# A change to a kernel

A Trainium2 kernel in Tile for eight cores. Each change is traced through the code before it is run; then its result is given, and at the end why.

## The inputs

From the reference program:

~~~python
kernel_name = 'mk_macaron_d1_jaxref_r4_7f045b'
~~~

The reference program's inputs, by name, type and shape, before any split over the cores:

~~~text
L0_attn_hidden: bfloat16 [8, 1024, 256]
L0_attn_Wk: bfloat16 [64, 256]
L0_attn_Wv: bfloat16 [64, 256]
L0_attn_Wq: bfloat16 [64, 256]
L0_attn_Wo: bfloat16 [256, 64]
L0_attn_ckw: bfloat16 [64, 4]
L0_attn_ckb: bfloat16 [64]
L0_attn_cvw: bfloat16 [64, 4]
L0_attn_cvb: bfloat16 [64]
L0_attn_cqw: bfloat16 [64, 4]
L0_attn_cqb: bfloat16 [64]
L0_attn_mW1: bfloat16 [64, 64]
L0_attn_mW2: bfloat16 [64, 64]
L0_attn_aW: bfloat16 [64, 256]
L0_attn_ab: bfloat16 [64]
L0_attn_eW: bfloat16 [64, 256]
L0_attn_eb: bfloat16 [64]
L0_attn_tW: bfloat16 [64, 256]
L0_attn_tb: bfloat16 [64]
L0_attn_norm_g: bfloat16 [256]
L0_attn_gW: bfloat16 [256, 256]
L0_attn_gb: bfloat16 [256]
L0_ffn_gate_w: bfloat16 [256, 8]
L0_ffn_w1: bfloat16 [8, 256, 1024]
L0_ffn_w2: bfloat16 [8, 1024, 256]
~~~

## The kernel

This version passes the check below. Parts that the changes do not touch are left out, as marked.

~~~python
import numpy as np
import ml_dtypes
from concourse import mybir
import concourse.bass as bass
G = [list(range(8))]
bf = mybir.dt.bfloat16
f32 = mybir.dt.float32
hf = mybir.dt.float16
i32 = mybir.dt.int32
ALU = mybir.AluOpType
ACT = mybir.ActivationFunctionType
AX = mybir.AxisListType
CAP = 320
SLOTS = 384
def input_shard_spec():
    return {
        "L0_ffn_w1": (("core_a", "core_b", "hbm"), None, None),
        "L0_ffn_w2": (("core_a", "core_b", "hbm"), None, None),
    }
def _consts():
    p = np.arange(128)[:, None]
    m = np.arange(128)[None, :]
    parts_b, parts_f, parts_h, parts_w = {}, {}, {}, {}
    parts_b["ident"] = (p == m)
    parts_h["ident"] = (p == m)
    parts_w["ith"] = np.repeat(np.repeat(16.0 * np.arange(21), 64)[None, :], 128, 0)
    parts_w["itl"] = np.repeat(np.repeat(1.0 * np.arange(16), 64)[None, :], 128, 0)
    parts_w["itT"] = np.repeat(np.arange(64)[None, :], 128, 0)
    parts_w["itJ"] = np.repeat((np.arange(64) % 8 * 8 + np.arange(64) // 8)[None, :], 128, 0)
# ... lines 30 to 35 stand in the diff
        for q in range(128):
            if 128 * c + q < 320:
                selc[(128 * c + q + 1) // 16, c, q] = 1
    parts_b["mtr"] = np.concatenate([m[:, :64] == p % 64, m[:, :64] + 64 == p], 1)
    parts_b["eye2"] = m % 64 == p
    s4 = np.zeros((128, 384))
    m4 = np.zeros((128, 4, 32))
    for a in range(4):
        s4[a:84:4] = selc.reshape(128, 384)[0:21]
        m4[a:84:4, a] = 1
    parts_b["selc"] = s4
    parts_b["m4"] = m4.reshape(128, 128)
    parts_h["la"] = np.repeat((p < 64) / -576.0, 128, 1)
    parts_h["le"] = np.repeat((p >= 64) / 64.0, 128, 1)
    parts_h["maskab"] = (m[:, :64] == p % 64)
    parts_h["maske"] = (m[:, :64] + 64 == p)
    parts_h["negi"] = -1.0 * (p == m[:, :64] + 64)
# ... lines 53 to 59 stand in the diff
    parts_f["top1"] = (p < 64)
    parts_f["one64"] = np.ones((128, 64))
    def pack(parts):
        off, cols, o = {}, [], 0
        for k, v in parts.items():
            v = np.asarray(v, dtype=np.float32)
            off[k] = (o, v.shape[1])
            o += v.shape[1]
            cols.append(v)
        return np.concatenate(cols, 1), off
    b, bo = pack(parts_b)
    f, fo = pack(parts_f)
    h, ho = pack(parts_h)
    w, wo = pack(parts_w)
    core = np.zeros((8, 128, 1), np.float32)
    for c in range(8):
        core[c, :, 0] = 8 - c
    return b.astype(ml_dtypes.bfloat16), bo, f, fo, core, h.astype(np.float16), ho, w.astype(ml_dtypes.bfloat16), wo
def kernel(tc, ins, outs):
    nc = tc.nc
    V, S, P, T = nc.vector, nc.scalar, nc.gpsimd, nc.tensor
    cbn, bo, cfn, fo, coren, chn, ho, cwn, wo = _consts()
    I = {k[3:]: v for k, v in ins.items()}
    hid = I["attn_hidden"]
    out = outs[0]
    pid = nc.partition_id()
    with tc.sbuf_pool(name="cst", bufs=1) as cp, tc.sbuf_pool(name="wrk", bufs=2) as wp, \
            tc.sbuf_pool(name="sm", bufs=2) as sp, \
            tc.tile_pool(name="dr", bufs=1, space=bass.MemoryType.DRAM) as dp, \
            tc.psum_pool(name="ps", bufs=2) as pp:
        def ps(shape, tag, dt=f32):
            return pp.tile(shape, dt, name=tag, tag=tag, bufs={"ph": 1, "pe": 2, "pu": 1, "po": 1, "pO": 1, "pp": 2}[tag])
# ... lines 92 to 101 left out
        for h in range(2):
            nc.sync.dma_start(out=xb[:, h * 4:h * 4 + 4], in_=hid[bass.ds(pid, 1)].rearrange("o (j p) d -> p (o j) d", p=128)[:, h * 4:h * 4 + 4])
        nc.scalar.dma_start(out=cbt[:], in_=nc.inline_tensor(cbn, name="cb")[:, :])
        nc.scalar.dma_start(out=gw[:], in_=I["ffn_gate_w"].rearrange("(k p) e -> p k e", p=128))
        nc.scalar.dma_start(out=cft[:], in_=nc.inline_tensor(cfn, name="cf")[:, :])
# ... lines 107 to 112 left out
        def cb(k):
            o, n = bo[k]
            return cbt[:, o:o + n]
        def cf(k):
            o, n = fo[k]
            return cft[:, o:o + n]
# ... lines 119 to 121 left out
        ident = cb("ident")
        idh = ch("ident")
        wraw = cp.tile([128, 4, 256], bf, name="wraw")
        cw = cp.tile([128, 4], bf, name="cw")
        cwq = cp.tile([64, 4], bf, name="cwq")
        gWr = cp.tile([128, 2, 256], bf, name="gWr")
        Wor = cp.tile([128, 2, 64], bf, name="Wor")
        ngc = cp.tile([128, 2], bf, name="ngc")
        gbr = cp.tile([1, 2, 256], bf, name="gbr")
        mw = cp.tile([64, 2, 64], bf, name="mw")
        w1t = cp.tile([128, 2, 1024], bf, name="w1t")
        w2t = cp.tile([128, 8, 256], bf, name="w2t")
        bb = cp.tile([128, 4], bf, name="bb")
        P.memset(bb[:], 0.0)
        P.dma_start(out=cw[0:64, :], in_=I["attn_ckw"][:, :])
        P.dma_start(out=cw[64:128, :], in_=I["attn_cvw"][:, :])
        P.dma_start(out=cwq[:], in_=I["attn_cqw"][:, :])
        P.dma_start(out=ngc[:], in_=I["attn_norm_g"].rearrange("(k p) -> p k", p=128))
        nc.sync.dma_start(out=wraw[0:64, 0, :], in_=I["attn_Wk"][:, :])
        nc.sync.dma_start(out=wraw[64:128, 0, :], in_=I["attn_Wv"][:, :])
        nc.sync.dma_start(out=wraw[0:64, 1, :], in_=I["attn_Wq"][:, :])
        nc.sync.dma_start(out=cwt[:], in_=nc.inline_tensor(cwn, name="cw_")[:, :])
        nc.sync.dma_start(out=wraw[0:64, 2, :], in_=I["attn_aW"][:, :])
        nc.sync.dma_start(out=wraw[64:128, 2, :], in_=I["attn_eW"][:, :])
        nc.sync.dma_start(out=wraw[0:64, 3, :], in_=I["attn_tW"][:, :])
        nc.sync.dma_start(out=gWr[:], in_=I["attn_gW"].rearrange("(k p) d -> p k d", p=128))
# ... lines 148 to 165 stand in the diff
        def warm(n, tag="pO"):
            t = ps([128, 512], tag)
            for _ in range(n):
                T.matmul(t[:], zz[:, 0:128], zz[:], start=True, stop=True)
        g24 = cp.tile([128, 2, 3, 8], bf, name="g24")
        res = {}
        def router():
            pg = ps([128, 8], "pe")
            for k in range(2):
                T.matmul(pg[:], cb("ones"), gw[:, k, :], start=(k == 0), stop=(k == 1))
            gc = cp.tile([128, 2, 8], f32, name="gc")
            for k in range(2):
                V.scalar_tensor_tensor(out=gc[:, k], in0=pg[:], scalar=-1.0 / 256, in1=gw[:, k], op0=ALU.mult, op1=ALU.add)
            for i in range(3):
                V.tensor_copy(g24[:, :, i, :], gc[:])
                if i < 2:
                    V.tensor_tensor(gc[:], gc[:], g24[:, :, i, :], op=ALU.subtract)
        def argmax(pl, n, evl, tag):
            v = sp.tile([128, n, 8], f32, name="rv" + tag)
            mx = sp.tile([128, n], f32, name="rmx" + tag)
            V.tensor_reduce(v[:], pl.rearrange("p n (s e) -> p n e s", s=3), axis=AX.X, op=ALU.add)
            V.tensor_reduce(mx[:], v[:], axis=AX.X, op=ALU.max)
            V.tensor_tensor(v[:], v[:], mx[:].unsqueeze(2).to_broadcast([128, n, 8]), op=ALU.is_equal)
            V.tensor_tensor(v[:], v[:], cf("it8").unsqueeze(1).to_broadcast([128, n, 8]), op=ALU.mult)
            V.tensor_reduce(evl, v[:], axis=AX.X, op=ALU.max)
        def route_all(evl):
            xT = cp.tile([128, 8, 2, 128], bf, name="rxTa")
            pl = ps([128, 8, 24], "po")
            for q in range(4):
                pt = ps([128, 2, 2, 128], ("pp", "pp", "pu", "ph")[q], bf)
                for j in range(2):
                    for k in range(2):
                        T.transpose(pt[:, j, k, :], xb[:, q * 2 + j, k * 128:(k + 1) * 128], ident)
                if q % 2:
                    V.tensor_copy(xT[:, q * 2:q * 2 + 2], pt[:])
                else:
                    S.copy(xT[:, q * 2:q * 2 + 2], pt[:])
            for q in (0, 2, 1, 3):
                for j in (q * 2, q * 2 + 1):
                    for k in range(2):
                        T.matmul(pl[:, j, :], xT[:, j, k, :], g24[:, k].rearrange("p s e -> p (s e)"), start=(k == 0), stop=(k == 1))
            argmax(pl[:], 8, evl, "a")
# ... lines 208 to 231 stand in the diff
                T.transpose(pt[:, k, 0:128], wraw[:, 2, d], ident)
                T.transpose(pt[:, k, 128:192], wraw[0:64, 3, d], ident[0:64, 0:64])
            S.copy(WT[:, :, 8:10, :].rearrange("p k a n -> p k (a n)")[:, :, 0:192], pt[:])
            gWT = cp.tile([128, 2, 256], hf, name="gWT")
            pt = ps([128, 2, 2, 128], "pp")
            for k in range(2):
                for o in range(2):
                    T.matmul(pt[:, k, o, :], gWr[:, o, k * 128:(k + 1) * 128], dn[:, o, :], start=True, stop=True)
            S.copy(gWT[:], pt[:].rearrange("p k o m -> p k (o m)"))
            gbn = cp.tile([1, 256], hf, name="gbn")
            V.tensor_tensor(gbn[:], gbr[:, 0, :], gbr[:, 1, :], op=ALU.mult)
            WoT = cp.tile([64, 256], hf, name="WoT")
            pt = ps([64, 2, 128], "pe", bf)
            for k in range(2):
                T.transpose(pt[:, k, :], Wor[:, k, :], ident)
            S.copy(WoT[:], pt[:].rearrange("p k m -> p (k m)"))
            st = cp.tile([128, 192], f32, name="st0")
            V.memset(st[:], 0.0)
            pt = ps([64, 2, 64], "pe", bf)
            T.transpose(pt[:, 0, :], mw[:, 0, :], ident[0:64, 0:64])
            T.transpose(pt[:, 1, :], mw[:, 1, :], ident[0:64, 0:64])
            V.tensor_copy(st[0:64, 0:64], pt[:, 0, :])
            V.tensor_copy(st[0:64, 64:128], pt[:, 1, :])
            V.tensor_copy(st[0:64, 128:192], mw[:, 1, :])
            stb = cp.tile([128, 128], hf, name="stb0")
            V.tensor_copy(stb[:], st[:, 64:192])
            stD = cp.tile([128, 2, 64], hf, name="stD0")
            V.tensor_copy(stD[:], st[:, 0:64].unsqueeze(1).to_broadcast([128, 2, 64]))
            base = cp.tile([64, 2, 64], hf, name="base0")
            V.tensor_copy(base[:], st[0:64, 0:64].unsqueeze(1).to_broadcast([64, 2, 64]))
            w2i = [cp.tile([128, 2, 64], hf, name=f"w2i{i}") for i in range(2)]
            for i in range(2):
                V.tensor_copy(w2i[i][64:128], ch("negi")[64:128, :].unsqueeze(1).to_broadcast([64, 2, 64]))
            V.tensor_copy(w2i[0][0:64], st[0:64, 64:128].unsqueeze(1).to_broadcast([64, 2, 64]))
            res.update(WT=WT, gWT=gWT, gbn=gbn, WoT=WoT, st=st, stb=stb, stD=stD, base=base, w2i=w2i, bbf=bbf)
        shared = {"incl": incl}
        def mt(shape, dt, name):
            if name not in shared:
                shared[name] = cp.tile(shape, dt, name=name)
            return shared[name]
        def moe(evl, rows, tag, final, mid, first=lambda: None):
            eva = mt([128, 64], f32, "eva")
            with tc.collective(replica_groups=G, shared_outs=[eva[:]], sems=1) as cc:
                inc = cc.remote_dma_broadcast_einops(eva[:].rearrange("p (r f) -> p r f", r=8), evl[:], remote_sem=cc.sems[0], repeat="R p f -> S p R f")
                cc.wait_inc(cc.sems[0], inc, acquire=[eva[:]])
            first()
            mk = mt([128, 64], bf, "mk")
            V.tensor_scalar(mk[:], eva[:], crt[:, 0:1], None, op0=ALU.is_equal)
# ... lines 280 to 298 stand in the diff
            ith = cw_("ith").rearrange("p (a t) -> p a t", a=21)
            itl = cw_("itl").rearrange("p (a t) -> p a t", a=16)
            itT = cw_("itJ" if final else "itT")
            plist = ps([84, 4, 32], "pu")
            oll = ohl[:].rearrange("p a l t -> p t (a l)")
            for h in range(2):
                sl = slice(h * 32, h * 32 + 32)
                V.tensor_tensor(olo[:, :, sl], lob[:, sl].unsqueeze(1).to_broadcast([128, 16, 32]), itl[:, :, sl], op=ALU.is_equal)
                S.activation(ohl[:, 0, :, sl], olo[:, :, sl], ACT.Copy, scale=cf("pcol"))
                V.tensor_tensor(ohh[:, h * 8:h * 8 + 8], hib[:, sl].rearrange("p (g a) -> p g a", a=4).unsqueeze(2).to_broadcast([128, 8, 21, 4]), ith[:, :, 0:4].unsqueeze(1).to_broadcast([128, 8, 21, 4]), op=ALU.is_equal)
                V.tensor_tensor(ohl[:, 1, :, sl], olo[:, :, sl], itT[:, sl].unsqueeze(1).to_broadcast([128, 16, 32]), op=ALU.mult)
                for t in range(h * 32, h * 32 + 32, 4):
                    T.matmul(plist[:], ohh[:, t // 4].rearrange("p v a -> p (v a)"), oll[:, t:t + 4, :], start=(t == 0), stop=(t == 60))
            lst = mt([84, 4, 32], bf, "lst")
            V.tensor_tensor(lst[:], plist[:], cb("m4")[0:84].rearrange("p (a n) -> p a n", a=4), op=ALU.mult)
            pidx = ps([128, 3, 2, 16], "pe")
            sel = cb("selc").rearrange("p (c q) -> p c q", c=3)
            for c in range(3):
                for a in range(4):
                    T.matmul(pidx[:, c].rearrange("p a b -> p (a b)"), sel[0:84, c, :], lst[:, a, :], start=(a == 0), stop=(a == 3))
            im = mt([128, 6, 16], f32, "im")
            V.tensor_tensor(im[:], pidx[:].rearrange("p c a b -> p (c a) b"), cf("lom").rearrange("p (c b) -> p c b", b=16), op=ALU.mult)
            ir = mt([128, 3, 2], f32, "ir")
            V.tensor_reduce(ir[:].rearrange("p c a -> p (c a)"), im[:], axis=AX.X, op=ALU.add)
            gi = mt([128, 3], i32, "gi")
            V.scalar_tensor_tensor(out=gi[:], in0=ir[:, :, 1], scalar=128.0, in1=ir[:, :, 0], op0=ALU.mult, op1=ALU.add)
            xg = mt([128, 3, 256], bf, "xg")
# ... lines 326 to 332 stand in the diff
            exs = mt([128, 8, 8], f32, "exs")
            evs = mt([128, 8], f32, "evs")
            own = bass.ds(pid * 8, 8)
            w = {}
            def row_a():
                V.tensor_tensor(oh8[:], eva[:].unsqueeze(1).to_broadcast([128, 8, 64]), cf("it8").unsqueeze(2).to_broadcast([128, 8, 64]), op=ALU.is_equal)
                w["pt8"] = ps([128, 8, 64], "ph")
                T.matmul(w["pt8"][:].rearrange("p e t -> p (e t)"), cb("ones"), oh8[:].rearrange("p e t -> p (e t)"), start=True, stop=True)
            def row_b():
                pt8 = w["pt8"]
                V.tensor_tensor_scan(out=in8[:].rearrange("p e t -> p (e t)"), data0=cw_("rst"), data1=pt8[:].rearrange("p e t -> p (e t)"), initial=0.0, op0=ALU.mult, op1=ALU.add)
                V.tensor_copy(evs[:], eva[:, own])
                V.tensor_copy(ohs[:], oh8[:, :, own])
                V.tensor_copy(exs[:], pt8[:, :, own])
                V.tensor_tensor(exs[:], in8[:, :, own], exs[:], op=ALU.subtract)
            def row_c():
                w["pp8"] = ps([128, 8, 8], "ph")
                T.matmul(w["pp8"][:].rearrange("p e t -> p (e t)"), cb("tri"), ohs[:].rearrange("p e t -> p (e t)"), start=True, stop=True)
            def row_d():
                V.tensor_tensor(exs[:], exs[:], w["pp8"][:], op=ALU.add)
                V.tensor_tensor(exs[:], exs[:], ohs[:], op=ALU.mult)
                pos = mt([128, 8], f32, "pos")
                V.tensor_reduce(pos[:], exs[:].rearrange("p e t -> p t e"), axis=AX.X, op=ALU.add)
                ta = mt([128, 8], f32, "ta")
                tb = mt([128, 8], f32, "tb")
                V.tensor_scalar(ta[:], pos[:], 128.5, 896.0, op0=ALU.is_gt, op1=ALU.mult)
                V.tensor_scalar(tb[:], pos[:], 256.5, 896.0, op0=ALU.is_gt, op1=ALU.mult)
                V.tensor_tensor(ta[:], ta[:], tb[:], op=ALU.add)
                V.tensor_scalar(tb[:], pos[:], CAP + 0.5, 1.0e6, op0=ALU.is_gt, op1=ALU.mult)
                V.tensor_tensor(ta[:], ta[:], tb[:], op=ALU.add)
                V.scalar_tensor_tensor(out=ta[:], in0=evs[:], scalar=-128.0, in1=ta[:], op0=ALU.mult, op1=ALU.add)
                w["ri"] = mt([128, 8], i32, "ri")
                V.scalar_tensor_tensor(out=w["ri"][:], in0=ta[:], scalar=1023.0, in1=pos[:], op0=ALU.add, op1=ALU.add)
            def slot_rows():
                ti = mt([128, 3], i32, "ti")
                tj = mt([128, 3], i32, "tj")
                V.tensor_copy(ti[:], ir[:, :, 1])
                V.tensor_scalar(tj[:], ti[:], 7, 3, op0=ALU.bitwise_and, op1=ALU.logical_shift_left)
                V.tensor_scalar(ti[:], ti[:], 3, None, op0=ALU.arith_shift_right)
                V.tensor_tensor(ti[:], ti[:], tj[:], op=ALU.add)
                V.scalar_tensor_tensor(out=ir[:, :, 0], in0=ti[:], scalar=128.0, in1=ir[:, :, 0], op0=ALU.mult, op1=ALU.add)
                V.tensor_scalar(ir[:, :, 1], cf("posc"), incl[:, 64:65], 1.0e6, op0=ALU.is_gt, op1=ALU.mult)
                V.tensor_tensor(sgi[:], ir[:, :, 0], ir[:, :, 1], op=ALU.add)
            N = (128, 128, 64)
            mv = mt([128, 3, 2], f32, "fmv")
            rs = mt([128, 3], f32, "frs")
            xn = mt([128, 3, 256], hf, "fxn")
            new = "fxnT" not in shared
            xnT = mt([128, 3, 2, 128], hf, "fxnT")
            if new:
                P.memset(xnT[:, 2, :, 64:128], 0.0)
            hT = mt([128, 3, 8, 128], hf, "fhT")
            y = mt([128, 3, 256], bf if final else hf, "fz" if final else "fy")
            pl = ps([128, 3, 8], "po")
            pts = [None] * 3
            sgi = mt([128, 3], i32, "sgi")
            def norm(c):
# ... lines 390 to 393 left out
                S.activation(rs[0:n, c:c + 1], mv[0:n, c, 1:2], ACT.Ln, bias=cf("eps")[0:n])
                S.activation(rs[0:n, c:c + 1], rs[0:n, c:c + 1], ACT.Exp, scale=-0.5)
            def scale(c):
                n = N[c]
                V.tensor_scalar(xn[0:n, c], xg[0:n, c, :], mv[0:n, c, 0:1], rs[0:n, c:c + 1], op0=ALU.subtract, op1=ALU.mult)
            def trans(c):
# ... lines 400 to 403 left out
                S.copy(xnT[:, c, :, 0:n], pts[c][:, :, 0:n])
            def up(c):
                n = N[c]
                for f4 in range(2):
                    ph = ps([128, 4, 128], "pp")
                    for f in range(4):
                        for k in range(2):
                            T.matmul(ph[:, f, 0:n], w1t[:, k, (f4 * 4 + f) * 128:(f4 * 4 + f + 1) * 128], xnT[:, c, k, 0:n], start=(k == 0), stop=(k == 1))
                    if f4:
                        S.activation(hT[:, c, 4:8, 0:n], ph[:, :, 0:n], ACT.Relu)
                    else:
                        V.tensor_scalar(hT[:, c, 0:4, 0:n], ph[:, :, 0:n], 0.0, None, op0=ALU.max)
            nm = mt([128, 3], f32, "fnm")
            ex = mt([128, 3, 8], f32, "fex")
            sm = mt([128, 3], f32, "fsm")
            gp = mt([128, 3], f32, "fgp")
# ... lines 420 to 423 left out
            def prob():
                V.tensor_reduce(nm[:], pl[:], axis=AX.X, op=ALU.max)
                V.tensor_tensor(ex[:], pl[:], nm[:].unsqueeze(2).to_broadcast([128, 3, 8]), op=ALU.subtract)
                S.activation(ex[:], ex[:], ACT.Exp)
            def prob2():
                V.tensor_reduce(sm[:], ex[:], axis=AX.X, op=ALU.add)
                V.tensor_scalar(sm[:], sm[:], 2.0, None, op0=ALU.mult)
                V.reciprocal(gp[:], sm[:])
            def down(c):
                n = N[c]
                py = ps([128, 256], "pu")
                for f in range(8):
                    T.matmul(py[0:n], hT[:, c, f, 0:n], w2t[:, f, :], start=(f == 0), stop=(f == 7))
                if final:
                    V.scalar_tensor_tensor(out=y[0:n, c], in0=py[0:n], scalar=gp[0:n, c:c + 1], in1=xg[0:n, c, :], op0=ALU.mult, op1=ALU.add)
                else:
                    V.tensor_scalar(y[0:n, c], py[0:n], gp[0:n, c:c + 1], None, op0=ALU.mult)
            def ffn(send, wm):
                norm(0)
                norm(1)
                scale(0)
                trans(0)
                norm(2)
                scale(1)
                trans(1)
                up(0)
                scale(2)
                trans(2)
                logit()
                prob()
                up(1)
# ... lines 455 to 466 stand in the diff
                if not final:
                    row_c()
                down(2)
                send(2)
# ... lines 471 to 478 stand in the diff
                    def send(c):
                        incs.append(cc.remote_dma_broadcast_einops(ya[c, :, 0:N[c], :], y[0:N[c], c], remote_sem=cc.sems[c], repeat="R p f -> S R p f"))
                    ffn(send, 30)
                    for c in range(3):
                        cc.wait_inc(cc.sems[c], incs[c], acquire=[ya[:]])
                return ya[:].rearrange("c r p d -> (c r p) d"), w["ri"]
            za = cp.tile([128, 2, 8, 256], bf, name="za")
            zb = cp.tile([128, 4, 256], bf, name="zb")
            ra = cp.tile([128, 8, 2], i32, name="ra")
            rb = cp.tile([128, 4], i32, name="rb")
            orow = out.rearrange("b s d -> (b s) d")
            with tc.collective(replica_groups=G, shared_outs=[za[:], zb[:], ra[:], rb[:]], sems=5, stream="out") as cc:
                incs = []
                def send(c):
                    if c == 0:
                        incs.append(cc.remote_dma_broadcast_einops(ra[:], sgi[:, 0:2], remote_sem=cc.sems[3], repeat="R p f -> S p R f"))
                        incs.append(cc.remote_dma_broadcast_einops(rb[:].unsqueeze(2), sgi[0:64, 2:3], remote_sem=cc.sems[4], repeat="R (a p) f -> S (R p) a f", sizes={"p": 16}))
                    if c < 2:
                        incs.append(cc.remote_dma_broadcast_einops(za[:, c], y[:, c], remote_sem=cc.sems[c], repeat="R p f -> S p R f"))
                    else:
                        incs.append(cc.remote_dma_broadcast_einops(zb[:], y[0:64, c], remote_sem=cc.sems[c], repeat="R (a p) f -> S (R p) a f", sizes={"p": 16}))
                ffn(send, 0)
                cc.wait_inc(cc.sems[3], incs[0], acquire=[ra[:]])
                cc.wait_inc(cc.sems[4], incs[1], acquire=[rb[:]])
                for c in range(3):
                    cc.wait_inc(cc.sems[c], incs[2 + c], acquire=[za[:, c]] if c < 2 else [zb[:]])
                    for e in range(8 if c < 2 else 4):
                        idx = ra[:, e, c:c + 1] if c < 2 else rb[:, e:e + 1]
                        src = za[:, c, e, :] if c < 2 else zb[:, e, :]
                        put = P.indirect_dma_start(out=orow, out_offset=bass.IndirectOffsetOnAxis(ap=idx, axis=0), in_=src, in_offset=None, oob_is_err=False)
                        tc.declare_no_dep(put.ins, group="rows", reason="every token has one expert and one slot: the scatters write different rows")
                        tc.add_to_no_dep_group("rows", put.ins)
        def fetch(yrows, ri, j, k):
            P.indirect_dma_start(out=ygz[k][:], out_offset=None, in_=yrows, in_offset=bass.IndirectOffsetOnAxis(ap=ri[:, j:j + 1], axis=0), oob_is_err=False)
            return ygz[k]
        ev1 = cp.tile([128, 8], f32, name="ev1")
        with tc.manual_schedule(engines={EN.PE, EN.Activation, EN.DVE, EN.Pool}):
            warm(7)
            router()
# ... lines 518 to 524 stand in the diff
        V.memset(hT_[:, :, 0:4], 0.0)
        kT = cp.tile([64, 8, 128], hf, name="kT")
        av = cp.tile([128, 8, 128], hf, name="av")
        qT = cp.tile([64, 8, 128], hf, name="qT")
        qq = cp.tile([128, 8, 128], f32, name="qq")
        qAB = cp.tile([128, 8, 128], hf, name="qAB")
        kCD = cp.tile([128, 8, 2, 64], hf, name="kCD")
        kt = cp.tile([128, 8, 64], hf, name="kt")
        k2 = cp.tile([128, 8], f32, name="k2")
        Gs = cp.tile([128, 8, 128], hf, name="Gs")
        M1 = cp.tile([128, 8, 128], hf, name="M1")
        gate = cp.tile([128, 8, 256], hf, name="gate")
        ABD = cp.tile([128, 8, 2, 128], f32, name="ABD")
        CD = cp.tile([128, 8, 2, 128], f32, name="CD")
        P.memset(ABD[0:64, :, 1, :], 0.0)
        zer = cp.tile([128, 128], f32, name="zer")
        V.memset(zer[:], 0.0)
        nth = cp.tile([128, 8], f32, name="nth")
# ... lines 543 to 547 left out
        def ln_a(j):
            c = C[j]
            V.tensor_tensor(x1[:, j, :], xb[:, j, :], ygz[j][:], op=ALU.add)
# ... lines 551 to 555 left out
            S.activation(c["rs"][:], c["mv"][:, 1:2], ACT.Ln, bias=cf("eps"))
            S.activation(c["rs"][:], c["rs"][:], ACT.Exp, scale=-0.5)
        def ln_b(j):
            c = C[j]
            hn = wp.tile([128, 256], hf, name="hn")
            V.tensor_scalar(hn[:], x1[:, j, :], c["mv"][:, 0:1], c["rs"][:], op0=ALU.subtract, op1=ALU.mult)
            c["hn"] = hn
        def ln_t(j):
            c = C[j]
            hn = c["hn"]
            pt = ps([128, 2, 128], "po" if j % 2 else "ph", hf)
            for k in range(2):
                T.transpose(pt[:, k, :], hn[:, k * 128:(k + 1) * 128], idh)
            c["pt"] = pt
        def ln_c(j):
            S.copy(hT_[:, :, 4 + j * 128:4 + (j + 1) * 128], C[j]["pt"][:])
        def proj_k(j):
            c = C[j]
            c0 = 1 + j * 128
            c["pk"] = pk = ps([128, 128], "pu")
            for n in range(8):
                T.matmul(pk[:], WT[:, n // 4, n % 4, :], hT_[:, n // 4, c0 + n % 4:c0 + n % 4 + 128], start=(n == 0), stop=(n == 7))
            S.activation(av[:, j, :], pk[:], ACT.Identity, bias=bbf[:, 0:1])
            P.tensor_copy(kT[:, j, :], av[0:64, j, :])
        def proj_q(j):
            c = C[j]
            c0 = 1 + j * 128
            c["pq"] = pq = ps([128, 128], "pp")
            for n in range(8):
                T.matmul(pq[:], WT[:, n // 4, 4 + n % 4, :], hT_[:, n // 4, c0 + n % 4:c0 + n % 4 + 128], start=(n == 0), stop=(n == 7))
            S.activation(qq[:, j, :], pq[:], ACT.Identity, bias=bbf[:, 1:2])
            P.tensor_copy(qT[:, j, :], qq[0:64, j, :])
        def proj_g(j):
# ... lines 589 to 594 left out
            c["ptk"] = ps([128, 64], "pp", hf)
            T.transpose(c["ptk"][:], av[0:64, j, :], idh[0:64, 0:64])
        def proj_gate(j):
            S.copy(gate[:, j, :], C[j]["pg"][:])
# ... lines 599 to 602 left out
        def theta(j0, j1):
            n = (j1 - j0) * 128
            pj = ps([64, 512], "pe")
            for k in range(2):
                T.matmul(pj[:, 0:n], WT[:, k, 9, 0:64], hT_[:, k, 4 + j0 * 128:4 + j1 * 128], start=(k == 0), stop=(k == 1))
# ... lines 608 to 611 left out
            V.tensor_scalar(tz[:, 0:n], pj[:, 0:n], bbf[0:64, 3:4], 0.0, op0=ALU.add, op1=ALU.max)
            S.activation(tn[:, 0:n], tn[:, 0:n], ACT.Exp, scale=-1.0)
# ... lines 614 to 619 left out
        def gates_pae(j, reps=1):
            c = C[j]
            c["thp"] = wp.tile([128, 128], hf, name="thp", bufs=3)
            c["pae"] = ps([128, 128], "pp")
            for r in range(reps):
                for k in range(2):
                    T.matmul(c["pae"][:], WT[:, k, 8, :], hT_[:, k, 4 + j * 128:132 + j * 128], start=(k == 0), stop=(k == 1))
        def gates_thp(j):
            S.activation(C[j]["thp"][:], C[j]["pae"][:], ACT.Tanh, bias=bbf[:, 2:3], scale=0.5)
        def gates_pAE(j, reps=1):
            c = C[j]
            c["pAE"] = ps([128, 2, 128], "pp")
# ... lines 632 to 635 left out
        def gates_AE(j):
            c = C[j]
            c["AE"] = wp.tile([128, 2, 128], f32, name="AE", bufs=3)
            S.activation(c["AE"][:], c["pAE"][:], ACT.Identity, scale=0.45, bias=cf("c50"))
        def gates_dt(j):
            V.tensor_tensor_scan(out=CD[:, j, 1, :], data0=C[j]["AE"][:, 1, :], data1=idh, initial=0.0, op0=ALU.mult, op1=ALU.add)
        def gates_ct(j):
            V.tensor_tensor_scan(out=CD[:, j, 0, :], data0=C[j]["AE"][:, 0, :], data1=CD[:, j, 1, :], initial=0.0, op0=ALU.mult, op1=ALU.add)
# ... lines 644 to 646 left out
        def gates_d1(j):
            c = C[j]
            SC.tensor_tensor_scan(out=ABD[64:128, j, 1, :], data0=c["AE"][64:128, 1, :], data1=zer[64:128, :], initial=1.0, op0=ALU.mult, op1=ALU.add)
        def gates_ab2(j):
            c = C[j]
            SC.tensor_tensor_scan(out=ABD[:, j, 0, :], data0=c["AE"][:, 0, :], data1=ABD[:, j, 1, :], initial=cf("top1"), op0=ALU.mult, op1=ALU.add)
        def gates_pgG(j):
            c = C[j]
            c["pG"] = ps([128, 2, 128], "pp")
# ... lines 656 to 660 left out
        def gates_gs(j):
            if j < 7:
                S.activation(Gs[:, j, :], C[j]["pG"][:, 1, :], ACT.Copy, scale=CD[:, j, 0, 127:128])
        def gates_tr(j):
            c = C[j]
            if j < 7:
                c["Tr"] = wp.tile([128, 2, 64], f32, name="Tr")
                P.tensor_tensor(c["Tr"][:], mtr.rearrange("p (a b) -> p a b", a=2), ABD[:, j, :, 127:128].to_broadcast([128, 2, 64]), op=ALU.mult)
        def gates_kcd(j):
            P.tensor_tensor(kCD[:, j], kt[:, j, :].unsqueeze(1).to_broadcast([128, 2, 64]), CD[:, j, :, 127:128].to_broadcast([128, 2, 64]), op=ALU.mult)
        def gates_qab(j):
            P.tensor_tensor(qAB[:, j, :], qq[:, j, :], ABD[:, j, 0, :], op=ALU.mult)
# ... lines 673 to 681 left out
        def out_zab(j):
            c = C[j]
            c["zAB"] = wp.tile([128, 128], hf, name="zAB")
            P.tensor_tensor(c["zAB"][:], c["zT"][:], ABD[:, j, 0, :], op=ALU.mult)
# ... lines 686 to 698 left out
        def out_rT(j):
            c = C[j]
            c["rT"] = wp.tile([64, 128], hf, name="rT")
            S.copy(c["rT"][:], c["pr"][:])
# ... lines 703 to 711 left out
        def out_so(j):
            c = C[j]
            P.tensor_scalar(c["so"][:], c["so"][:], 1.0 / 256, 1e-6, op0=ALU.mult, op1=ALU.add)
            P.tensor_tensor(c["so"][:], c["so"][:], nhalf[:, 0:1], op=ALU.pow)
# ... lines 716 to 719 left out
        def out_x2(j):
            P.tensor_tensor(x2b[:, j, :], C[j]["og"][:], x1[:, j, :], op=ALU.add)
        def out_send(j):
            x2inc.append(c2.remote_dma_broadcast_einops(x2a[j], x2b[:, j, :], remote_sem=c2.sems[j], repeat="R p f -> S R p f"))
        def route_t(j):
            c = C[j]
            c["pt"] = ps([128, 2, 128], "pp", bf)
            for k in range(2):
                T.transpose(c["pt"][:, k, :], x2b[:, j, k * 128:(k + 1) * 128], ident)
        def route_x(j):
            c = C[j]
            c["xT"] = wp.tile([128, 2, 128], bf, name="rxTb")
            S.copy(c["xT"][:], c["pt"][:])
        def route_l(j):
            c = C[j]
            c["pl"] = ps([128, 24], "pp")
            for k in range(2):
                T.matmul(c["pl"][:], c["xT"][:, k, :], g24[:, k].rearrange("p s e -> p (s e)"), start=(k == 0), stop=(k == 1))
        def route_s(j):
            S.copy(lg2[:, j, :], C[j]["pl"][:])
        def plain(eng, j):
            eng.dma_start(out=out.rearrange("b (j p) d -> j b p d", p=128)[j], in_=x2a[j])
        def state(j):
            c, o = C[j], C[j - 1]
            pu = o["pu"]
            T.matmul(c["ph"][:, 0:128], o["dhr"][:, 0:2, :].rearrange("p a b -> p (a b)"), Gs[:, j - 1, :], start=False, stop=False)
            T.matmul(c["ph"][:, 128:192], Gs[:, j - 1, :], o["dhr"][:, 0, :], start=False, stop=True)
            T.matmul(pu[:, 64:128], o["aCD"][:].rearrange("p a b -> p (a b)"), o["dhr"][:, 2, :], start=False, stop=False)
            T.matmul(pu[:, 128:192], o["eCD"][:].rearrange("p a b -> p (a b)"), o["dhr"][:, 3, :], start=False, stop=False)
            T.matmul(pu[:, 0:64], kCD[:, j - 1].rearrange("p a b -> p (a b)"), o["dhr"][:, 0, :], start=False, stop=True)
        def first_b(j):
# ... lines 751 to 754 left out
            o["pu"] = ps([128, 192], "pu")
            T.matmul(o["pu"][:], tr, o["st"][:], start=True, stop=False)
        def first_base(j):
            c = C[j]
            c["base"] = wp.tile([64, 2, 64], hf, name="base")
            S.copy(c["base"][:], c["pb"][:].unsqueeze(1).to_broadcast([64, 2, 64]))
        def first_h(j):
            c = C[j]
            c["ph"] = ps([128, 192], "ph")
            b2 = c["base"][:].rearrange("p a b -> p (a b)")
            if j == 0:
                T.matmul(c["ph"][:, 0:128], b2, kT[:, j, :], start=True, stop=True)
                T.matmul(c["ph"][:, 128:192], kT[:, j, :], b2[:, 0:64], start=True, stop=True)
            else:
                T.matmul(c["ph"][:, 128:192], kT[:, j, :], b2[:, 0:64], start=True, stop=False)
                T.matmul(c["ph"][:, 0:128], b2, kT[:, j, :], start=False, stop=False)
        SC = V
        REPS = 1
        mtr = cb("mtr")
# ... lines 774 to 776 left out
        with tc.manual_schedule(engines={EN.PE, EN.Activation, EN.DVE, EN.Pool}):
            for s in range(8):
                fetch(yr1, ri1, s, s)
# ... lines 780 to 795 left out
            with tc.collective(replica_groups=G, shared_outs=[x2a[:]], sems=8, stream="x2") as c2:
# ... lines 797 to 806 left out
                for j in range(8):
# ... lines 808 to 816 left out
                    S.activation(av[0:64, j, :], c["ph"][0:64, 0:128], ACT.Silu)
                    S.activation(dea[:, 3, :], c["ph"][:, 128:192], ACT.Silu)
                    th = wp.tile([128, 64], f32, name="th")
                    S.activation(th[:], c["ph"][:, 128:192], ACT.Tanh, scale=0.5)
                    if j:
                        V.tensor_copy(w2[0:64, :, :], o["pu"][0:64, 64:128].unsqueeze(1).to_broadcast([64, 2, 64]))
                        out_phq(j - 1)
                    gates_ct(j)
                    if j:
                        c["stb"] = wp.tile([128, 128], hf, name="stb")
                        S.copy(c["stb"][:], o["pu"][:, 64:192])
# ... lines 828 to 836 left out
                    S.copy(dea[:, 2, :], pet[:])
# ... lines 838 to 842 left out
                    V.tensor_scalar(wv[:], th[:], -0.5, 0.5, op0=ALU.mult, op1=ALU.add)
                    m_ = wp.tile([128, 64], f32, name="m_")
                    V.scalar_tensor_tensor(out=m_[:], in0=dea[:, 3, :], scalar=1.0, in1=wv[:], op0=ALU.subtract, op1=ALU.mult)
# ... lines 846 to 851 left out
                    if j < 7:
                        c["aCD"] = wp.tile([128, 2, 64], hf, name="aCD")
                        c["eCD"] = wp.tile([128, 2, 64], hf, name="eCD")
                        cdl = CD[:, j, :, 127:128].to_broadcast([128, 2, 64])
                        V.tensor_tensor(c["aCD"][:], dea[:, 3:4, :].to_broadcast([128, 2, 64]), cdl, op=ALU.mult)
# ... lines 857 to 861 left out
                    V.scalar_tensor_tensor(out=dea[:, 0:2, :], in0=m_[:].unsqueeze(1).to_broadcast([128, 2, 64]), scalar=1.0, in1=pd[:].unsqueeze(1).to_broadcast([128, 2, 64]), op0=ALU.add, op1=ALU.mult)
# ... lines 863 to 865 left out
                    V.tensor_scalar(ss[:], n3[:, 0:1], n3[:, 3:4], 25.0, op0=ALU.add, op1=ALU.max)
                    rr = sp.tile([128, 1], f32, name="rr")
                    P.tensor_tensor(rr[:], ss[:], nhalf[:, 0:1], op=ALU.pow)
                    if j:
                        c["st"] = wp.tile([128, 192], f32, name="st")
                        S.copy(c["st"][:], o["pu"][:])
                        c["stD"] = wp.tile([128, 2, 64], hf, name="stD")
                        S.copy(c["stD"][:], o["pu"][:, 0:64].unsqueeze(1).to_broadcast([128, 2, 64]))
                    g(gates_AE, j + 1)
                    if j < 7:
                        first_b(j + 1)
                        first_base(j + 1)
                        V.tensor_tensor(c["eCD"][:], dea[:, 2:3, :].to_broadcast([128, 2, 64]), cdl, op=ALU.mult)
# ... lines 879 to 925 left out
                V.tensor_tensor(x2b[:, 7, :], C[7]["og"][:], x1[:, 7, :], op=ALU.add)
# ... lines 927 to 940 left out
        with tc.manual_schedule(engines={EN.PE, EN.Activation, EN.DVE, EN.Pool}):
            argmax(lg2[:], 8, ev2[:], "b")
            moe(ev2, x2a[:].rearrange("j r p d -> (j r p) d"), "f2", True, lambda: plain(P, 7), lambda: (plain(P, 5), plain(P, 6)))
~~~

## The check

Each version is built for the chip and then run in the instruction-level simulator with its race detector on. The run must end, and the outputs must be finite and agree with the reference within bounds. A version can fail by a data race, a semaphore race, a deadlock, NaN or inf, wrong values, a read of memory that it has not written, or a refusal by the build. The simulator fills memory that was never written with NaN and refuses most reads of bytes that still belong to an earlier tile. Tile gives a tile its slot at its first write; tiles of one tag take their slots in the order in which the code first writes them, while other ready work may be reordered; a deadlock over slots is found when the kernel is built.

## Change 1, to the kernel above

~~~diff
--- before.py
+++ after.py
@@ -30,6 +30,7 @@
     parts_w["rst"] = np.repeat(np.tile(np.arange(64) > 0, 8)[None, :], 128, 0)
     parts_h["ones"] = np.ones((128, 128))
     parts_b["tri"] = (p <= m)
+    parts_b["big"] = 16384.0 * (p == m)
     parts_b["ones"] = np.ones((128, 128))
     selc = np.zeros((128, 3, 128))
     for c in range(3):
@@ -53,7 +54,7 @@
     parts_f["pcol"] = p
     parts_f["it8"] = np.repeat(8 - np.arange(8)[None, :], 128, 0)
     parts_f["lom"] = np.repeat(((m[:, :16]) == (p + 1) % 16)[:, None, :], 6, 1).reshape(128, 96)
-    parts_f["posc"] = p + 1 + 128 * np.arange(3)[None, :]
+    parts_f["posc"] = p + 1 - 16384 + 128 * np.arange(3)[None, :]
     parts_f["c50"] = np.full((128, 1), 0.5)
     parts_f["c95"] = np.full((128, 1), 0.95)
     parts_f["eps"] = np.full((128, 1), 1e-5)
@@ -148,18 +149,19 @@
         nc.sync.dma_start(out=Wor[:], in_=I["attn_Wo"].rearrange("(k p) d -> p k d", p=128))
         nc.sync.dma_start(out=w1t[:], in_=I["ffn_w1"].rearrange("o (k p) f -> p (o k) f", p=128))
         nc.sync.dma_start(out=w2t[:], in_=I["ffn_w2"].rearrange("o (k p) d -> p (o k) d", p=128))
-        P.dma_start(out=mw[:, 0, :], in_=I["attn_mW1"][:, :])
-        P.dma_start(out=mw[:, 1, :], in_=I["attn_mW2"][:, :])
-        P.dma_start(out=gbr[:, 0, :], in_=I["attn_gb"][:].unsqueeze(0))
-        P.dma_start(out=gbr[:, 1, :], in_=I["attn_norm_g"][:].unsqueeze(0))
-        for i, (a, b) in enumerate((("ckb", "cvb"), ("cqb", "cqb"), ("ab", "eb"))):
-            P.dma_start(out=bb[0:64, i:i + 1], in_=I["attn_" + a][:].unsqueeze(1))
-            P.dma_start(out=bb[64:128, i:i + 1], in_=I["attn_" + b][:].unsqueeze(1))
-        P.dma_start(out=bb[0:64, 3:4], in_=I["attn_tb"][:].unsqueeze(1))
+        def late_loads():
+            P.dma_start(out=mw[:, 0, :], in_=I["attn_mW1"][:, :])
+            P.dma_start(out=mw[:, 1, :], in_=I["attn_mW2"][:, :])
+            P.dma_start(out=gbr[:, 0, :], in_=I["attn_gb"][:].unsqueeze(0))
+            P.dma_start(out=gbr[:, 1, :], in_=I["attn_norm_g"][:].unsqueeze(0))
+            for i, (a, b) in enumerate((("ckb", "cvb"), ("cqb", "cqb"), ("ab", "eb"))):
+                P.dma_start(out=bb[0:64, i:i + 1], in_=I["attn_" + a][:].unsqueeze(1))
+                P.dma_start(out=bb[64:128, i:i + 1], in_=I["attn_" + b][:].unsqueeze(1))
+            P.dma_start(out=bb[0:64, 3:4], in_=I["attn_tb"][:].unsqueeze(1))
         nhalf = cp.tile([128, 8], f32, name="nhalf")
         V.memset(nhalf[:], -0.5)
         incl = cp.tile([128, 65], f32, name="incl")
-        V.memset(incl[:, 0:1], 0.0)
+        V.memset(incl[:, 0:1], -16384.0)
         ygz = [cp.tile([128, 256], hf, name=f"yg{i}") for i in range(8)]
         for t in ygz:
             V.memset(t[:], 0.0)
@@ -208,24 +210,31 @@
         dk = cp.tile([128, 4, 128], bf, name="dk")
         dq = cp.tile([64, 4, 2, 64], bf, name="dq")
         dn = cp.tile([128, 2, 128], bf, name="dn")
+        cwf = cp.tile([128, 4], f32, name="cwf")
+        cwqf = cp.tile([64, 4], f32, name="cwqf")
         def prep_diag():
-            V.tensor_tensor(dk[:], ident.unsqueeze(1).to_broadcast([128, 4, 128]), cw[:].unsqueeze(2).to_broadcast([128, 4, 128]), op=ALU.mult)
-            V.tensor_tensor(dq[:].rearrange("p a r n -> p a (r n)"), cb("eye2")[0:64, :].unsqueeze(1).to_broadcast([64, 4, 128]), cwq[:].unsqueeze(2).to_broadcast([64, 4, 128]), op=ALU.mult)
-            V.tensor_tensor(dn[:], ident.unsqueeze(1).to_broadcast([128, 2, 128]), ngc[:].unsqueeze(2).to_broadcast([128, 2, 128]), op=ALU.mult)
+            V.tensor_copy(cwf[:], cw[:])
+            V.tensor_copy(cwqf[:], cwq[:])
+            for i in range(4):
+                S.activation(dk[:, i, :], ident, ACT.Copy, scale=cwf[:, i:i + 1])
+            for i in range(4):
+                S.activation(dq[:, i].rearrange("p r n -> p (r n)"), cb("eye2")[0:64, :], ACT.Copy, scale=cwqf[:, i:i + 1])
         WT = cp.tile([128, 2, 10, 128], hf, name="WT")
         bbf = cp.tile([128, 4], f32, name="bbf")
         def prep_taps():
-            for k in range(2):
+            for n in range(4):
+                k = n % 2
                 d = slice(k * 128, k * 128 + 128)
-                pt = ps([128, 512], "pp")
-                T.matmul(pt[:], wraw[:, 0, d], dk[:].rearrange("p a n -> p (a n)"), start=True, stop=True)
-                S.copy(WT[:, k, 0:4, :], pt[:].rearrange("p (a n) -> p a n", a=4))
-                pt = ps([128, 512], "pp")
-                T.matmul(pt[:], wraw[0:64, 1, d], dq[:].rearrange("p a r n -> p (a r n)"), start=True, stop=True)
-                S.copy(WT[:, k, 4:8, :], pt[:].rearrange("p (a n) -> p a n", a=4))
+                pt = ps([128, 512], ("pp", "pp", "pu", "ph")[n])
+                if n < 2:
+                    T.matmul(pt[:], wraw[:, 0, d], dk[:].rearrange("p a n -> p (a n)"), start=True, stop=True)
+                else:
+                    T.matmul(pt[:], wraw[0:64, 1, d], dq[:].rearrange("p a r n -> p (a r n)"), start=True, stop=True)
+                S.copy(WT[:, k, n // 2 * 4:n // 2 * 4 + 4, :], pt[:].rearrange("p (a n) -> p a n", a=4))
         def prep():
             V.tensor_copy(bbf[:], bb[:])
             V.tensor_scalar(bbf[:, 2:3], bb[:, 2:3], 0.5, None, op0=ALU.mult)
+            V.tensor_tensor(dn[:], ident.unsqueeze(1).to_broadcast([128, 2, 128]), ngc[:].unsqueeze(2).to_broadcast([128, 2, 128]), op=ALU.mult)
             pt = ps([128, 2, 192], "pe", bf)
             for k in range(2):
                 d = slice(k * 128, k * 128 + 128)
@@ -280,19 +289,19 @@
             ptot = ps([128, 64], "pe")
             T.matmul(ptot[:], cb("ones"), mk[:], start=True, stop=True)
             ppos = ps([128, 64], "pe")
-            T.matmul(ppos[:], cb("tri"), mk[:], start=True, stop=True)
+            T.matmul(ppos[:], cb("tri"), mk[:], start=True, stop=False)
+            T.matmul(ppos[:], cb("big"), mk[:], start=False, stop=True)
+            warm(6)
             incl = mt([128, 65], f32, "incl")
-            V.tensor_tensor_scan(out=incl[:, 1:65], data0=cf("one64"), data1=ptot[:], initial=0.0, op0=ALU.mult, op1=ALU.add)
-            u = mt([128, 64], f32, "u")
+            V.tensor_tensor_scan(out=incl[:, 1:65], data0=cf("one64"), data1=ptot[:], initial=-16384.0, op0=ALU.mult, op1=ALU.add)
+            u = mt([128, 64], i32, "u")
             V.tensor_tensor(u[:], incl[:, 0:64], ppos[:], op=ALU.add)
-            posi = mt([128, 64], i32, "posi")
-            V.tensor_tensor(posi[:], u[:], mk[:], op=ALU.mult)
             lo = mt([128, 64], i32, "lo")
             lob = mt([128, 64], bf, "lob")
             hib = mt([128, 64], bf, "hib")
-            V.tensor_scalar(lo[:], posi[:], 15, None, op0=ALU.bitwise_and)
+            V.tensor_scalar(lo[:], u[:], 15, None, op0=ALU.bitwise_and)
+            V.tensor_tensor(hib[:], u[:], lo[:], op=ALU.subtract)
             V.tensor_copy(lob[:], lo[:])
-            V.tensor_tensor(hib[:], posi[:], lo[:], op=ALU.subtract)
             ohh = mt([128, 16, 21, 4], bf, "ohh")
             ohl = mt([128, 2, 16, 64], bf, "ohl")
             olo = mt([128, 16, 64], bf, "olo")
@@ -326,7 +335,6 @@
             for c in range(3):
                 n = 128 if c < 2 else 64
                 P.indirect_dma_start(out=xg[0:n, c, :], out_offset=None, in_=rows, in_offset=bass.IndirectOffsetOnAxis(ap=gi[0:n, c:c + 1], axis=0))
-            mid()
             oh8 = mt([128, 8, 64], bf, "oh8")
             in8 = mt([128, 8, 64], f32, "in8")
             ohs = mt([128, 8, 8], bf, "ohs")
@@ -455,12 +463,8 @@
                 prob2()
                 if final:
                     slot_rows()
-                else:
-                    row_a()
                 down(0)
                 send(0)
-                if not final:
-                    row_b()
                 up(2)
                 down(1)
                 send(1)
@@ -471,8 +475,12 @@
                 warm(wm)
                 if not final:
                     row_d()
-            warm(4)
+                    prep()
+            mid()
+            warm(9)
             if not final:
+                row_a()
+                row_b()
                 ya = dp.tile([3, 8, 128, 256], hf, name="ya" + tag)
                 with tc.collective(replica_groups=G, shared_outs=[ya[:]], sems=3) as cc:
                     incs = []
@@ -518,7 +526,7 @@
             route_all(ev1[:])
             prep_diag()
             prep_taps()
-            yr1, ri1 = moe(ev1, hid.rearrange("b s d -> (b s) d"), "f1", False, prep)
+            yr1, ri1 = moe(ev1, hid.rearrange("b s d -> (b s) d"), "f1", False, lambda: None, late_loads)
         WT, gWT, gbn, WoT, st, stb, stD, base, w2i, bbf = (res[k] for k in ("WT", "gWT", "gbn", "WoT", "st", "stb", "stD", "base", "w2i", "bbf"))
         x1 = cp.tile([128, 8, 256], f32, name="x1")
         hT_ = cp.tile([128, 2, 1024 + 4], hf, name="hdT")
~~~

### Trace

1. The hunks in order.
   - `_consts` adds `big` to the bf16 pack (128 columns, 256 B per partition) and shifts `posc` by -16384.
   - The Pool loads of `mw`, `gbr` and `bb` move into `late_loads`. `incl[:, 0:1]` is set to -16384.
   - `prep_diag` gains f32 copies `cwf` and `cwqf` and builds `dk`, `dq` with ScalarE. `dn` moves to `prep`. `prep_taps` uses tags pp, pp, pu, ph.
   - In `moe`, `ppos` becomes a two-matmul group, `warm(6)` is added on tag pO, the scan starts at -16384, `u` becomes i32 and `posi` goes.
   - `mid()` moves past the definition of `ffn`, and `row_a`, `row_b` move out in front of it. `prep()` follows `row_d()`, and `warm(4)` becomes `warm(9)`.
   - The first `moe` call passes an empty `mid` and `late_loads` as `first`.

2. Numbers of the position code. `big` is 16384 on the diagonal, a power of two and exact in bf16. The group gives ppos[m,t] = rank within column t, plus 16384·mk[m,t]. `incl[:, t]` is -16384 plus the total of the columns before t.
   - Owned token, t=0, rank 1: -16384 + 1 + 16384 = 1.
   - Owned token in a middle column with 130 before it, rank 3: -16254 + 16387 = 133.
   - Last column with 1000 before it, rank 2: -15384 + 16386 = 1002.

   These are the old 1-based positions. All sums stay far below 2^24, so the fp32 adds and the i32 write are exact.

3. What happens to tokens not owned? Formerly `posi` was 0 for them, which hit high bucket 0 and low bucket 0. Now u lies between -16384 and -16384 + 8192 at most, so it is negative. `lo` is `u & 15` on int32 raw bits, 0 to 15. `hib` is u - lo, a negative multiple of 16, and bf16 rounding of something near -16000 cannot reach the 0..320 in `ith`. Their `ohh` rows are therefore all zero, and whatever `lob` selects is multiplied away. The old contribution landed at position 0, and `selc` starts at (0+1)//16 with `lom` picking remainder 1 for q=0, so position 0 was never read. Dropping it alters no selected slot.

4. Does a large owned position go wrong? Position 320 has hib 320, in row 20 of `ith`, with lo 0. Position 336 has hib 336, exact in bf16 and above the table. Position 8192 is also above it. Empty slots still sum to zero and gather row 0, as before.

5. The other reader of the shifted values is `V.tensor_scalar(ir[:, :, 1], cf("posc"), incl[:, 64:65], 1.0e6, ...)`. Both sides carry -16384, so p+1+128c > total is unchanged. With total 200, c=1, p=71: 200-16384 is not greater than 200-16384; p=72 is. No printed line reads `incl` or `posc` for anything else. `row_d` takes its positions from `in8` and `pp8`, and those have no offset. In the second `moe` the same `incl` tile is found in `shared`; the scan writes 1:65, so column 0 keeps -16384.

6. Accumulation flags. `start=True, stop=False` followed by `start=False, stop=True` writes the same 64 columns of one pe tile. The Trainium skill's PSUM page says the first matmul clears the bits and a later one without the flag adds where bits are set. Could `warm(6)` with `start=True` clear them? It comes after the second matmul and writes a pO tile, and the tags total 1+2+1+1+1+2 = 8 banks, so the bank is another. The DVE add reads `incl` from SBUF and only `ppos` from PSUM, which is one PSUM tensor input.

7. `warm(6)` and slot waits. pO has one buffer. In the second `moe`, earlier pO holders are in the loop, some of it left out; their readers are issued before this point, and nothing they need is printed as coming from a later instruction. The wait can be met. The same holds for `warm(9)`.

8. Are `mw`, `gbr` or `bb` read before `late_loads`? The printed readers are `V.tensor_copy(bbf[:], bb[:])`, the `bb[:, 2:3]` scaling, the `gbr` product, and the `mw` transposes and copy. All are in `prep`. `first()` runs right after the `eva` collective, and `prep()` runs inside `ffn`, after `row_d()`. Writes therefore precede reads in the code, and Tile inserts the semaphores. `P.memset(bb[:], 0.0)` still comes first, a tracked write after write. Pool DMAs in `first()` lead to the gathers on the same queue, with no dependence back.

9. Is `prep` still called exactly once, and before `res[...]`? The first `moe` has final False, so `ffn(send, 30)` reaches `row_d(); prep()`. The final call skips it. `res` is filled when `moe` returns. Inside the collective `prep` uses pe and pp tiles, whose previous holders were consumed earlier in `ffn`. It issues PE, ACT and DVE work that waits on no remote semaphore, so the later `wait_inc` lines cannot hold it in a cycle.

10. `dn` is written in `prep` before `T.matmul(pt[:, k, o, :], gWr..., dn[:, o, :])`, its only printed reader.

11. `prep_diag` values. dk[p,i,n] = ident[p,n]·cw[p,i], as before; `cwf` widens bf16 exactly. For dq, `dq[:, i]` flattens to [64,128], matching `eye2[0:64]`. Scale operands are [128,1] and [64,1] f32, the per-partition pointer form that the ScalarE page allows. `cw` and `cwq` come from early Pool DMAs.

12. `prep_taps` trips. n=0: k=0, pp, WT[:,0,0:4]. n=1: k=1, pp, WT[:,1,0:4]. n=2: k=0, pu, WT[:,0,4:8] from `dq`. n=3: k=1, ph, WT[:,1,4:8]. This is the same set as the old loop. [128,512] f32 is one bank, and pu and ph were last read by the copies in `route_all`.

13. `row_a`, `row_b` before `ffn`. `oh8`, `in8`, `ohs`, `exs`, `evs` and `w` are made above. `eva` has been acquired. `pt8` takes ph; `row_b` reads it, and `row_c` then takes ph for `pp8` after `ohs` is written. Tags in `trans` are left out; any use of ph there follows the last `pt8` read in code order, so it waits and proceeds.

14. `mid()` in the final call is `plain(P, 7)`. It still precedes the scatters that overwrite `out`. The `rows` exemption is declared on the scatters as a group, and the plain store joins no group in the printed lines, so the order is kept by tracking.

15. Space: `cbt` +256 B, `posi` -256 B, two tiny f32 tiles. The width line of `cbt` is left out. `cb()` takes offsets from `bo`, which include `big`.

16. Weighing. No fault was found. The riskiest new access is the read of `bb`, `mw` and `gbr` in `prep` after the deferred loads. It is closed by `first()` standing ahead of the `ffn` call that reaches `prep()`. Next is the signed offset, closed by `posc` and the initial value moving together. The forecast is a pass, with left-out lines as the residual risk.

Verdict before the run: it passes the check (chance of passing: 88 in 100).

### Result

The version passed the check.

## Why change 1 passed

A near version read memory that it had not written, or went out of bounds:

~~~text
concourse.bass_interp.WorkerFailure: Worker process crashed during simulation: 1 (exit code 1), 2 (exit code 1), 3 (exit code 1), 4 (exit code 1), 5 (exit code 1), 6 (exit code 1), 7 (exit code 1), 8 (exit code 1)
Worker 1 raised ValueError: Out of bounds access - some indices were bigger than the bounds check: 8191. The first is 50169 as a uint32, in I-372.
(The other workers' errors are in this exception's `raised`, and on stderr.)
~~~

From that version to this one:

~~~diff
--- before.py
+++ after.py
@@ -24,5 +24,5 @@
     parts_b["ident"] = (p == m)
     parts_h["ident"] = (p == m)
-    parts_w["ith"] = np.repeat(np.repeat(512 + 16.0 * np.arange(21), 64)[None, :], 128, 0)
+    parts_w["ith"] = np.repeat(np.repeat(16.0 * np.arange(21), 64)[None, :], 128, 0)
     parts_w["itl"] = np.repeat(np.repeat(1.0 * np.arange(16), 64)[None, :], 128, 0)
     parts_w["itT"] = np.repeat(np.arange(64)[None, :], 128, 0)
@@ -31,5 +31,5 @@
     parts_h["ones"] = np.ones((128, 128))
     parts_b["tri"] = (p <= m)
-    parts_b["big"] = 512.0 * (p == m)
+    parts_b["big"] = 16384.0 * (p == m)
     parts_b["ones"] = np.ones((128, 128))
     selc = np.zeros((128, 3, 128))
@@ -55,5 +55,5 @@
     parts_f["it8"] = np.repeat(8 - np.arange(8)[None, :], 128, 0)
     parts_f["lom"] = np.repeat(((m[:, :16]) == (p + 1) % 16)[:, None, :], 6, 1).reshape(128, 96)
-    parts_f["posc"] = p + 1 + 128 * np.arange(3)[None, :]
+    parts_f["posc"] = p + 1 - 16384 + 128 * np.arange(3)[None, :]
     parts_f["c50"] = np.full((128, 1), 0.5)
     parts_f["c95"] = np.full((128, 1), 0.95)
@@ -162,5 +162,5 @@
         V.memset(nhalf[:], -0.5)
         incl = cp.tile([128, 65], f32, name="incl")
-        V.memset(incl[:, 0:1], 0.0)
+        V.memset(incl[:, 0:1], -16384.0)
         ygz = [cp.tile([128, 256], hf, name=f"yg{i}") for i in range(8)]
         for t in ygz:
@@ -294,5 +294,5 @@
             warm(6)
             incl = mt([128, 65], f32, "incl")
-            V.tensor_tensor_scan(out=incl[:, 1:65], data0=cf("one64"), data1=ptot[:], initial=0.0, op0=ALU.mult, op1=ALU.add)
+            V.tensor_tensor_scan(out=incl[:, 1:65], data0=cf("one64"), data1=ptot[:], initial=-16384.0, op0=ALU.mult, op1=ALU.add)
             u = mt([128, 64], i32, "u")
             V.tensor_tensor(u[:], incl[:, 0:64], ppos[:], op=ALU.add)
~~~

The risky spot is the table match for tokens that the core's expert does not own. Dropping `posi` means `u` is no longer zeroed by `mk`, so the offset alone must keep those tokens out of `ith`. The code decides this.

In the near version owned tokens stood at 512 + position and `ith` covered 512 to 847, but `incl` started at 0. A token not owned has `u` equal to the running count of owned ones. While that count stood between 513 and 832, it matched the table at a slot that is read (512 is position 0, which is not read). The 8192 tokens over 8 experts average 1024 each, so at least one expert's count passes 512. Their `pcol` and `itT` terms were then added into the slot's sum in `plist`, and `gi` became a sum of several token numbers. The message's 50169 against 8191 fits. The instruction is likely the `xg` gather, which lacks `oob_is_err=False`; I-372 is not tied to a line.

In the passing version both starts of `incl` are -16384 (the memset and the scan's `initial`). A token not owned has at most -16384 + 8192 = -8192, so `hib` stays negative and meets no entry of 0 to 320. An owned one gets +16384 from `big`, back to its plain position. `posc` carries the same shift, so its comparison with `incl[:, 64:65]` holds.

On a chip. No chip run of this version is shown, and a pass in the simulator leaves that open.

The trace in hindsight. Step 3 decided it: it bounds `u` for tokens not owned and shows that their `hib` misses `ith`, which is just what the near version got wrong. Steps 2 and 5 recount correctly: 1, 133 and 1002, and p=71 against p=72 for a total of 200. The result settles for these inputs the doubts that rested on left-out lines: earlier pO holders in step 7, the tags of `trans` in step 13 and the width of `cbt` in step 15. Whether the near fault appears with an expert of at most 512 tokens is not run.

To carry over. When a mask multiply is replaced by a large offset, bound the value of every unselected element over the whole input range and check that none can fall inside the table that is compared. Check also that every other reader of the shifted values carries the same offset.
